# A change to a kernel

A Trainium2 kernel in raw Bass. Each change is traced through the code before it is run; then its result is given, and at the end why.

## The inputs

From the reference program:

~~~python
kernel_name = 'mk_gnn_preln_d4_gnn_r8_bb0fb2'
~~~

The reference program's inputs, by name, type and shape:

~~~text
x: float32 [6250, 128]
src: int32 [100000]
dst: int32 [100000]
edge_attr_128: float32 [100000, 128]
L0_gnn_W: float32 [128, 128]
L0_gnn_att_src: float32 [128]
L0_gnn_att_dst: float32 [128]
L0_gnn_bias: float32 [128]
L1_gnn_Wq: float32 [4, 128, 128]
L1_gnn_Wk: float32 [4, 128, 128]
L1_gnn_gamma: float32 [512]
L1_gnn_beta: float32 [512]
L1_gnn_Wr: float32 [512, 128]
L1_gnn_br: float32 [512]
L1_gnn_Wo: float32 [128, 512]
L1_gnn_bo: float32 [128]
L2_gnn_W_node: float32 [128, 128]
L2_gnn_b_node: float32 [128]
L2_gnn_W_e1: float32 [128, 128]
L2_gnn_b_e1: float32 [128]
L2_gnn_W_e2: float32 [128, 128]
L2_gnn_b_e2: float32 [128]
L2_gnn_W_fc1: float32 [128, 128]
L2_gnn_b_fc1: float32 [128]
L2_gnn_W_fc2: float32 [128, 128]
L2_gnn_b_fc2: float32 [128]
L3_gnn_W1: float32 [128, 256]
L3_gnn_b1: float32 [256]
L3_gnn_W2: float32 [256, 128]
L3_gnn_b2: float32 [128]
~~~

## The kernel

This version passes the check below. Parts that the changes do not touch are left out, as marked.

~~~python
from contextlib import ExitStack
import numpy as np
import concourse.bass as bass
from concourse import mybir
P = 128
C = 8
RING = 4
RING0 = 24
OVER_HT = 6
SHARED = 8
RING1 = 10
RING2 = 8
ROUND, GATHERED = 7, 4
# ... lines 14 to 39 left out
ds = bass.ds
# ... lines 41 to 51 left out
    def __init__(self, eng, sem, before=0):
        self.eng, self.sem, self.before, self.n = eng, sem, before, 0
    def add(self, ins):
        ins.then_inc(self.sem, 1)
        self.n += 1
        return ins
# ... lines 58 to 193 left out
def norm_phase(nc, k, m, name, table=None, x_from=None, x_kept=None, early=None, measured=True, product=None):
# ... lines 195 to 198 left out
    with ExitStack() as ctx:
# ... lines 200 to 216 left out
        def wait_rows(eng, g):
            if g in by_vector:
                eng.wait_ge(h_vector, by_vector.index(g) + 1)
            else:
                eng.wait_ge(h_scalar, G4 * (by_scalar.index(g) + 1))
        with nc.Block() as block:
# ... lines 223 to 318 left out
            def _(sp):
# ... lines 320 to 324 left out
                if early is not None:
                    sp.dma_start(m.src_idx[:], k.dram["src_tl"]).then_inc(early.idx_loaded, 16)
# ... lines 327 to 617 left out
def steps(eng, k, w, count, body, ring=RING):
    full = count // ring
    with eng.Fori(0, full) as i:
        for j in range(ring):
            body(lambda d, i=i, j=j: At(k, w, i, j + d, ring))
    for j in range(count % ring):
        body(lambda d, j=j: At(k, w, full, j + d, ring))
# ... lines 625 to 628 left out
def skewed(eng, count, place, slots, period=4):
    full = max(0, (count - 4) // period)
    def ends(first, last):
        for i in range(first, last):
            for offset, body in slots:
                if 0 <= i + offset < count:
                    body(place(0, i + offset))
    ends(-2, 2)
    if full:
        with eng.Fori(0, full) as turn:
            for i in range(2, 2 + period):
                for offset, body in slots:
                    body(place(turn, i + offset))
    ends(2 + period * full, count + 2)
def woven(eng, count, place, slots_of, period, before=None):
    full = (count - 4) // period
    def position(turn, i):
# ... lines 646 to 648 left out
        for offset, body in slots_of(None if plain else j):
            if offset is None:
                body(group)
            elif not isinstance(turn, int) or 0 <= i + offset < count:
                body(place(turn, i + offset))
# ... lines 654 to 662 left out
def over_chunks(eng, k, wide, body, ring=RING):
    if not wide:
        steps(eng, k, None, k.NC, lambda at: body(at(0)), ring)
    else:
        with eng.Fori(0, k.NW) as w:
            steps(eng, k, w, k.NC, lambda at: body(at(0)))
# ... lines 669 to 703 left out
def clear_bank(pe, m, bank, count, span=CW):
    pe.matmul(bank[:, 0:count * span], m.zeros[:], m.zeros[:, 0:span].unsqueeze(1).to_broadcast([1, count, span]), start=True, stop=False)
PARTS = 4
def wait_rows(eng, landed, uses):
    for part in landed:
        eng.wait_ge(part, uses * (16 * C // len(landed)))
def gather_part(pool, rows, idx, landed, table, q):
    per = C // len(landed)
    for t in range(q * per, (q + 1) * per):
        pool.indirect_dma_start(rows[:, t, :], None, table, bass.IndirectOffsetOnAxis(ap=idx[:, t:t + 1], axis=0)
                                ).then_inc(landed[q], 16)
def gather_chunk(pool, rows, idx, landed, table):
    for q in range(len(landed)):
        gather_part(pool, rows, idx, landed, table, q)
def gather_paced(pool, rows, idx, landed, table, turn, seen, ahead=None):
    parts = len(landed)
    for q in range(parts):
# ... lines 721 to 726 left out
        gather_part(pool, rows, idx, landed, table, q)
def gather_behind(pool, rows, idx, landed, table, seen, marks):
    per = C // (len(marks) + 1)
    for q in range(len(marks) + 1):
# ... lines 731 to 734 left out
        for t in range(q * per, (q + 1) * per):
            pool.indirect_dma_start(rows[:, t, :], None, table, bass.IndirectOffsetOnAxis(ap=idx[:, t:t + 1], axis=0)
# ... lines 737 to 739 left out
def copy_indices(pool, m, turn, b, count, ready):
    pool.tensor_copy(m.idx[b][:, 0:count * C], m.src_idx[:, ds(turn * (RING * C), count * C)]).then_inc(ready, 1)
def early_semaphores(nc, name):
    early = Names()
    early.gathered = [[nc.alloc_semaphore(f"{name}gathered{r}_{q}") for q in range(PARTS)] for r in range(RING1)]
    early.idx_ready = nc.alloc_semaphore(name + "idx_ready")
    early.idx_seen = nc.alloc_semaphore(name + "idx_seen")
    early.all = sum(early.gathered, []) + [early.idx_ready, early.idx_seen]
    return early
def early_rows(nc, name, rows, begun):
    early = Names()
    early.rows, early.begun = rows, begun
    early.gathered = [[nc.alloc_semaphore(f"{name}gathered{r}")] for r in range(len(rows))]
    early.idx_loaded, early.dst_loaded = nc.alloc_semaphore(name + "idx_loaded"), nc.alloc_semaphore(name + "dst_loaded")
    early.hT_kept = nc.alloc_semaphore(name + "hT_kept")
    early.all = sum(early.gathered, []) + [early.idx_loaded, early.dst_loaded, early.hT_kept]
    return early
def gather_straight(pool, k, m, early, table, first, count):
    over_hT = (RING0 - OVER_HT - 2) * C
    for n in range(first, min(first + count, len(early.rows) * C)):
        if n == over_hT:
            pool.wait_ge(early.hT_kept, 64)
        pool.indirect_dma_start(early.rows[n // C][:, n % C, :], None, table,
                                bass.IndirectOffsetOnAxis(ap=m.src_idx[:, n:n + 1], axis=0)).then_inc(early.gathered[n // C][0], 16)
def first_turn(pool, k, m, early, table):
    copy_indices(pool, m, 0, 0, turn_size(k, 0), early.idx_ready)
    pool.wait_ge(early.idx_ready, 1)
    pool.sem_inc(early.idx_seen, 1)
    for r in range(turn_size(k, 0)):
        gather_paced(pool, m.rows[r], m.idx[0][:, r * C:(r + 1) * C], early.gathered[r], table, 0, early.idx_seen,
                     early.gathered[r - 1] if r else None)
def gather_windows_of_ring(pool, k, m, s, table):
    for landed in s.gathered[0:RING]:
        wait_rows(pool, landed, 1)
        pool.sem_inc(s.idx_seen, 1)
    def chunk_rows(at):
        idx = s.idx[0][:, at.r * C:(at.r + 1) * C]
        pool.wait_ge(s.agg_ready, at.n + 1)
        pool.sem_inc(s.idx_seen, 1)
        pool.tensor_copy(idx, m.src_idx[:, ds(at.chunk * C, C)]).then_inc(s.idx_ready, 1)
        pool.wait_ge(s.idx_ready, at.n + 1)
        pool.sem_inc(s.idx_seen, 1)
        gather_chunk(pool, s.rows[at.r], idx, s.gathered_w[at.r], table)
    over_chunks(pool, k, True, chunk_rows)
def gather_ring(pool, k, m, s, table, begun, marks):
# ... lines 785 to 787 left out
    def copy(turn, b, count):
        pool.tensor_copy(s.idx[b][:, 0:count * C], m.src_idx[:, ds(turn * (ring * C), count * C)]).then_inc(s.idx_ready, 1)
    def one_turn(turn, b, first, count, following):
        pool.wait_ge(s.idx_ready, turn + 1)
        pool.sem_inc(s.idx_seen, 1)
        for r in range(first, count):
            if first == 0:
                pool.wait_ge(s.agg_ready, turn * ring + (r + 1 + RING - ring))
                pool.sem_inc(s.idx_seen, 1)
            if r == count - 1 and following:
                copy(turn + 1, 1 - b, following)
            if first == 0:
                gather_behind(pool, s.rows[r], s.idx[b][:, r * C:(r + 1) * C], s.gathered[r], table, s.idx_seen, marks(turn * ring, r - ring))
            else:
                gather_paced(pool, s.rows[r], s.idx[b][:, r * C:(r + 1) * C], s.gathered[r], table, turn, s.idx_seen,
                             s.gathered[r - 1] if r else None)
# ... lines 804 to 811 left out
def gather_by_window(pool, k, m, s, table):
    if s.early is not None:
        for landed in s.early.gathered:
            wait_rows(pool, landed, 1)
            pool.sem_inc(s.idx_seen, 1)
    def chunk_rows(at):
        idx = m.idx[0][:, at.r * C:(at.r + 1) * C]
        pool.wait_ge(s.rows_free[at.r], at.turn + 1)
        pool.sem_inc(s.idx_seen, 1)
        pool.tensor_copy(idx, m.src_idx[:, ds(at.chunk * C, C)]).then_inc(s.idx_ready, 1)
        pool.wait_ge(s.idx_ready, at.n + 1)
        pool.sem_inc(s.idx_seen, 1)
        gather_chunk(pool, m.rows[at.r], idx, s.gathered_w[at.r], table)
    over_chunks(pool, k, True, chunk_rows)
def gather_in_order(pool, k, m, s, table):
    first = 0 if s.early is None else 1
    idx_ready = s.idx_ready if s.early is None else s.early.idx_ready
    turns = -(-k.NC // RING)
    def one_turn(turn, b, count, ahead):
        pool.wait_ge(idx_ready, turn + 1)
        pool.sem_inc(s.idx_seen, 1)
        for r in range(count):
            pool.wait_ge(s.rows_free[r], turn + 1)
            pool.sem_inc(s.idx_seen, 1)
            if r == count - 1 and ahead:
                copy_indices(pool, m, turn + 1, 1 - b, ahead, idx_ready)
            gather_paced(pool, m.rows[r], m.idx[b][:, r * C:(r + 1) * C], s.gathered[r], table, turn, s.idx_seen,
                         s.gathered[r - 1] if r else None)
    if first == 0:
        copy_indices(pool, m, 0, 0, turn_size(k, 0), idx_ready)
# ... lines 842 to 848 left out
def gather_long_ring(pool, k, m, s, table, marks):
# ... lines 850 to 852 left out
    def copy(turn, b, count):
        pool.tensor_copy(s.idx[b][:, 0:count * C], m.src_idx[:, ds(turn * (ring * C), count * C)]).then_inc(s.idx_ready, 1)
    def one_turn(turn, b, count, following):
        pool.wait_ge(s.idx_ready, turn)
        pool.sem_inc(s.idx_seen, 1)
        for r in range(count):
            pool.wait_ge(s.rows_free[r % shared], (turn - 1) * (ring // shared) + (r // shared + 2))
            pool.sem_inc(s.idx_seen, 1)
            if r == count - 1 and following:
                copy(turn + 1, 1 - b, following)
            gather_behind(pool, s.rows[r], s.idx[b][:, r * C:(r + 1) * C], s.gathered[r], table, s.idx_seen, marks(turn * ring, r - ring))
# ... lines 864 to 870 left out
def gather_freed(pool, k, m, s, table, marks):
# ... lines 872 to 874 left out
    def copy(turn, b, count):
        pool.tensor_copy(s.idx[b][:, 0:count * C], m.src_idx[:, ds(turn * (ring * C), count * C)]).then_inc(s.idx_ready, 1)
    def one_turn(turn, b, count, following, first=False):
        pool.wait_ge(s.idx_ready, turn + 1)
        pool.sem_inc(s.idx_seen, 1)
        for r in range(count):
            pool.wait_ge(s.rows_free[r], turn + 1)
            pool.sem_inc(s.idx_seen, 1)
            if r == count - 1 and following:
                copy(turn + 1, 1 - b, following)
            if first:
                gather_paced(pool, s.rows[r], s.idx[b][:, r * C:(r + 1) * C], s.gathered[r], table, turn, s.idx_seen,
                             s.gathered[r - 1] if r else None)
            else:
                gather_behind(pool, s.rows[r], s.idx[b][:, r * C:(r + 1) * C], s.gathered[r], table, s.idx_seen, marks(turn * ring, r - ring))
# ... lines 890 to 899 left out
def arrived(s, at):
    return (s.gathered if at.w is None else s.gathered_w)[at.r]
def edge_resources(nc, m, ctx, name, onehots=2, early=None, onehot_width=CW):
# ... lines 903 to 910 left out
    s.gathered = [[sem(f"gathered{b}_{q}") for q in range(PARTS)] for b in range(RING)] if early is None else early.gathered
    s.gathered_w = s.gathered if early is None else [[sem(f"gathered_w{b}")] for b in range(RING)]
    s.idx_ready, s.idx_seen = sem("idx_ready"), sem("idx_seen")
    s.agg_ready, s.agg_free, s.added = sem("agg_ready"), sem("agg_free"), sem("added")
# ... lines 915 to 920 left out
    at = s.onehot[b] if len(s.onehot) == 2 else s.onehot[0]
# ... lines 922 to 933 left out
def attention_edges(nc, k, m, acc, ad, early):
    STEPS = C + 7
    with ExitStack() as ctx:
# ... lines 937 to 949 left out
        s.idx = [sb(f"idx{b}", [P, len(s.rows) * C], I32) for b in range(2)]
        with nc.Block() as block:
# ... lines 952 to 967 left out
            def _(v):
# ... lines 969 to 973 left out
                def path(wide):
                    W = CW if wide else W_NARROW
                    weights = weights_of[wide]
                    if wide:
                        for landed in early.gathered:
# ... lines 979 to 1002 left out
                    def add(at):
                        S = span_of(wide)
                        cols = ds(chunk_window(v, k, m, at), S)
                        v.wait_ge(s.agg_ready, at.n + 1)
                        for n, (window, part) in enumerate(((acc[:, 0, cols], slice(0, P)), (acc[0:HALF, 1, cols], slice(0, HALF)),
                                                            (acc[HALF:P, 1, cols], slice(HALF, P)))):
                            v.tensor_tensor(window, window, agg[at.b][part, n * S:(n + 1) * S], ALU.add).then_inc(s.added, 1)
                        v.wait_ge(s.added, 3 * at.n + 3)
                        v.sem_inc(s.agg_free, 1)
                        v.sem_inc(s.rows_free[at.r], 1)
# ... lines 1013 to 1038 left out
class Round:
    def __init__(self, number, half, static):
        self.n, self.b, self.half, self.static = number, number % 2 if static else None, half, static
def rounds_of(k):
    count = k.NC // ROUND
    return count, k.NC - count * ROUND
def over_rounds(eng, k, body):
    count, rest = rounds_of(k)
    assert count > LEAD + 2 and rest <= GATHERED and LEAD % 2 == 0
    loops = (count - 1 - LEAD) // 2
    for n in range(LEAD):
        body(Round(n, n // 2, True))
    with eng.Fori(0, loops) as i:
        for b in range(2):
            at = Round(i * 2 + (LEAD + b), i + LEAD // 2, False)
            at.b = b
            body(at)
    for n in range(LEAD + 2 * loops, count):
        body(Round(n, n // 2, True))
def plan_counts(v, k, m, planned, tile_first, tile_last, plan, fit):
    T = rounds_of(k)[0] * ROUND * C
# ... lines 1060 to 1069 left out
    at = tile_first.bitcast(F32)
# ... lines 1071 to 1086 left out
    ch.step(v.tensor_scalar(whole_no, m.src_idx[:], P - 1, None, ALU.bitwise_and))
    ch.step(v.tensor_copy(m.low[:], whole_no))
    ch.step(v.tensor_scalar(whole_no, m.src_idx[:], 7, None, ALU.logical_shift_right))
# ... lines 1090 to 1097 left out
def mixed_sum_edges(nc, k, m, name, table, x_to):
    NB = -(-k.N // P)
    rows_of = table[0:NB * P, :]
    GATHER = GATHERED
    L = (ROUND - GATHER) * C
# ... lines 1103 to 1107 left out
    rounds, rest = rounds_of(k)
    shares = [NB * 3 * n // (L - 1) for n in range(L)]
    LAG = LEAD - 1
    woven_count = rounds - LAG
    NORM = G4 + 7
    whole_by = lambda n: max(ROUND * (n - 1) + GATHER - 1, ROUND * (n - 1) + GATHER if SHARES // 2 * SHARE >= C else 0)
    assert all(PER_GROUP * (n - LAG + 1) <= whole_by(n) for n in range(LAG, rounds))
    assert GATHER % 2 == 0 and rest == 0 and woven_count <= woven_groups(k)
    assert max(banks[n + 1] - banks[n] for n in range(SHARE)) * SHARE_COLS <= 512
    with ExitStack() as ctx:
# ... lines 1118 to 1123 left out
        more = [sb(f"rows{n}", [P, C, P], F32) for n in range(2 * GATHER - RING)]
# ... lines 1125 to 1142 left out
        idx = [sb(f"idx{b}", [P, GATHER * C], I32) for b in range(2)]
# ... lines 1144 to 1150 left out
        s.gathered = [[sem(f"gathered{b}_{q}") for q in range(PARTS)] for b in range(len(slots))]
        s.gathered_w = s.gathered
        s.idx_ready, s.idx_seen = sem("idx_ready"), sem("idx_seen")
        s.agg_ready, s.agg_free, s.added = sem("agg_ready"), sem("agg_free"), sem("added")
# ... lines 1155 to 1167 left out
        late_y = lambda g: (agg[1], out_ps[rounds % 2])[g % 2]
        with nc.Block() as block:
            @block.sync
            def _(sp):
                groups = lambda of, g: of.rearrange("(n p) d -> p n d", p=P)[:, g * G4:(g + 1) * G4, :]
                for i, g in enumerate(pair):
                    sp.dma_start(x_of[i][:], groups(k.dram["x_dram"], g)).then_inc(x_loaded[i], 16)
                for t, d in ((w1, k.dram["W1"]), (w2, k.dram["W2"]), (b1, k.dram["b1"]), (bias, k.dram["b2"].partition_broadcast(P))):
                    sp.dma_start(t[:], d).then_inc(weights_loaded, 16)
                for i, g in enumerate(pair):
                    sp.wait_ge(h_ready, G4 * i + blocks_of(g))
                    sp.dma_start(groups(table, g)[:, 0:blocks_of(g), :], node_h[i].rearrange("p (b d) -> p b d", d=P)[:, 0:blocks_of(g), :]
                                 ).then_inc(table_stored, 16)
                for i, g in enumerate(pair):
                    sp.wait_ge(node_added, i + 1)
                    sp.dma_start(groups(k.dram["x_dram"], g), x_of[i][:]).then_inc(x_stored, 16)
                sp.wait_ge(x_stored, 32)
                for g in range(2):
                    sp.dma_start(x_of[g][:], groups(k.dram["x_dram"], g)).then_inc(x_loaded[g], 16)
                for g in range(k.NG):
                    sp.wait_ge(y_added, g + 2)
                    sp.dma_start(groups(x_to, g), x_of[g % 2][:]).then_inc(x_kept, 16)
                    if g + 2 < k.NG:
                        sp.wait_ge(x_kept, 16 * (g + 1))
                        sp.dma_start(x_of[g % 2][:], groups(k.dram["x_dram"], g + 2)).then_inc(x_loaded[g % 2], 16)
                sp.wait_ge(x_kept, 16 * k.NG)
                sp.wait_ge(weights_loaded, 64)
                sp.wait_ge(table_stored, 32)
            @block.gpsimd
            def _(pool):
                pool.iota(number_i, [[1, COLS]], base=0, channel_multiplier=0).then_inc(number_ready, 1)
                pool.wait_ge(table_stored, 32)
                def gather_round(at):
                    for j in range(GATHER):
                        r = GATHER * at.b + j
                        ahead = s.gathered[r - 1] if j else None
                        pool.wait_ge(s.rows_free[r], at.half + 1)
                        pool.sem_inc(s.idx_seen, 1)
                        if at.static and at.n < 2:
                            first = (at.n * ROUND + j) * C
                            gather_paced(pool, slots[r], m.src_idx[:, first:first + C], s.gathered[r], rows_of, at.half, s.idx_seen, ahead)
                        else:
                            if j == 0:
                                pool.wait_ge(s.idx_ready, at.n - 1)
                                pool.sem_inc(s.idx_seen, 1)
# ... lines 1213 to 1232 stand in the diff
                def relu(g, half, z):
                    act.wait_ge(z_ready, 2 * g + (half + 1))
                    if half == 0:
                        act.wait_ge(y_ready, g + 1)
                    act.activation(mid[:, half, 0:z.shape[1]], z, ACT.Relu, bias=b1[:, half:half + 1]).then_inc(mid_ready, 1)
                def node_lows():
                    for n, (func, scale, bias) in enumerate(((ACT.Abs, 1.0, 0.0), (ACT.Exp, -1.0, 0.0), (ACT.Ln, 1.0, 1.0))):
                        for i, g in enumerate(pair):
                            cols = slice(0, blocks_of(g) * P)
                            if n == 0:
                                act.wait_ge(node_z_ready, i + 1)
                            else:
                                act.wait_ge(node_low_ready, 2 * (n - 1) + i + 1)
                            act.activation(node_low[i][:, cols], (node_low if n else node_z)[i][:, cols], func, bias=bias, scale=scale).then_inc(node_low_ready, 1)
                def node_rows():
                    for i, g in enumerate(pair):
                        act.wait_ge(norm_chain, (i + 1) * NORM)
                        act.activation(node_rstd[:, i, :], node_mv[:, i, :, 1], ACT.Ln, bias=m.eps[:]).then_inc(log_ready, 1)
                        act.wait_ge(log_ready, i + 1)
                        act.activation(node_rstd[:, i, :], node_rstd[:, i, :], ACT.Exp, scale=-0.5).then_inc(rstd_ready, 1)
                    for i, g in enumerate(pair):
                        act.wait_ge(node_shift_ready, i + 1)
                        for b in range(blocks_of(g)):
                            act.activation(node_h[i][:, b * P:(b + 1) * P], x_of[i][:, b, :], ACT.Relu,
                                           bias=node_shift[:, i, b:b + 1], scale=node_rstd[:, i, b:b + 1]).then_inc(h_ready, 1)
                def narrow():
                    def keep(n, b, t):
                        share, bank = t // SHARE, t % SHARE
                        blocks = slice(banks[bank], banks[bank + 1])
                        place = count_ps[bank][:, 0:(banks[bank + 1] - banks[bank]) * SHARE_COLS]
                        act.wait_ge(counted, n * L + (t + 1 + SHARE))
                        act.activation(counts[b][:, blocks, share * SHARE_COLS:(share + 1) * SHARE_COLS],
                                       place.rearrange("p (n w) -> p n w", w=SHARE_COLS), ACT.Copy).then_inc(count_free, 1)
                    def body(at):
                        if at.static and at.n == 0:
                            act.wait_ge(parted, 10)
                            act.wait_ge(product_ready, 6)
                            act.wait_ge(table_stored, 32)
                        else:
                            act.wait_ge(products, at.n)
                        for t in range(L):
                            if not (at.static and at.n == rounds - 1):
                                keep(at.n + 1, 1 - at.b, t)
                            if t in (13, 16) and not (at.static and at.n < LAG):
                                relu(at.n - LAG, t // 16, agg[1][:])
# ... lines 1278 to 1282 left out
                    over_rounds(act, k, body)
# ... lines 1284 to 1295 left out
            def _(v):
# ... lines 1297 to 1365 left out
                def wide_path():
                    def make(at):
                        onehot_of(v, m, s, at.chunk, at.w, at.b)[1].then_inc(onehot_ready, 1)
                    def add(at):
                        window = acc[:, ds(chunk_window(v, k, m, at), CW)]
                        v.wait_ge(s.agg_ready, at.n + 1)
                        v.tensor_tensor(window, window, agg[at.b][:, 0:CW], ALU.add).then_inc(s.added, 1)
                        v.wait_ge(s.added, at.n + 1)
                        v.sem_inc(s.agg_free, 1)
                        v.sem_inc(s.rows_free[at.r], 1)
                    v.sem_inc(s.agg_free, 2)
                    for step in (node_take, node_bias, node_middle, node_to_x, node_shifts, node_turned):
                        step()
                    v.wait_ge(product_taken, 6)
                    v.wait_ge(weights_loaded, 64)
                    over_chunks_lagged(v, k, True, make, add, lambda w: next_window(v, m, windows, w))
                    late_groups(0, k.NG)
                def narrow():
                    def hots(n, t, first=False):
                        tile = n * (ROUND * C) + (GATHER * C + t)
                        if t % SHARE == 0 and not (first and t == 0):
                            v.wait_ge(counted, n * L + t)
                        q = t % HOTS
                        if t % SHARE == 0:
                            v.tensor_tensor(low_hot[q // SHARE][:], number_b[:].unsqueeze(1).to_broadcast([P, SHARE, P]),
                                            m.low[:, ds(tile, SHARE)].unsqueeze(2).to_broadcast([P, SHARE, P]), ALU.is_equal).then_inc(hot_ready, 1)
                        v.tensor_scalar(key_hot[q][:], number[:, 0:NB * SHARE_WIDTH[q % SHARE]], m.key[:, ds(tile, 1)], None,
                                        ALU.is_equal).then_inc(hot_ready, 1)
                    def make(n, j):
                        chunk = n * ROUND + j
                        v.tensor_tensor(place_hot[j % 2][:].rearrange("p (t w) -> p t w", w=W_NARROW),
                                        m.iota_f[:, 0:W_NARROW].unsqueeze(1).to_broadcast([P, C, W_NARROW]),
                                        m.place_f[:, ds(chunk * C, C)].unsqueeze(2).to_broadcast([P, C, W_NARROW]),
                                        ALU.is_equal).then_inc(placed_ready, 1)
                    def add(n, b, j):
                        g = n * GATHER + j
                        base = v.value_load(m.base_i[0:1, ds((n * ROUND + j) * C, 1)], min_val=0, max_val=k.N - 1)
                        window = acc[:, ds(base, SPAN)]
                        v.wait_ge(s.agg_ready, g + 1)
                        v.tensor_tensor(window, window, agg[0][:, 0:SPAN], ALU.add).then_inc(s.added, 1)
                        v.wait_ge(s.added, g + 1)
                        v.sem_inc(s.agg_free, 1)
                        v.sem_inc(s.rows_free[GATHER * b + j], 1)
                    def windows_of(n, b, half):
                        v.wait_ge(products, n + 1)
                        for i in range(half * SHARES // 2, (half + 1) * SHARES // 2):
                            base = v.value_load(m.base_i[0:1, ds((n * ROUND + GATHER) * C + i * SHARE, 1)], min_val=0, max_val=k.N - 1)
# ... lines 1413 to 1418 stand in the diff
                        for t in range(L):
                            if t == 1 and not second:
                                add(n - 1, 1 - b, 2)
                            if t == 2:
                                make(n, 0)
                            if t == 5 and not (at.static and n < LEAD):
# ... lines 1425 to 1430 stand in the diff
                                windows_of(n - 1, 1 - b, 0 if t == 10 else 1)
                            if t == 12:
                                add(n, b, 0)
                            if t == 13:
                                make(n, 2)
                            if t == 20:
                                add(n, b, 1)
                            if t == 21:
                                make(n, 3)
                            if not (at.static and n == rounds - 1):
                                hots(n + 1, t)
                    v.sem_inc(window_added, 2 * SHARES)
                    v.sem_inc(s.agg_free, 1)
                    node_take()
                    node_bias()
                    for t in range(L):
                        hots(0, t, True)
                        if t == 0:
                            node_middle()
                        if t == SHARE - 1:
                            node_to_x()
                            node_shifts()
                        if t == 7:
                            node_turned()
                        if t == 9:
                            node_parts()
                    v.wait_ge(product_taken, 6)
                    v.wait_ge(weights_loaded, 64)
                    over_rounds(v, k, body)
                    b = rounds % 2
# ... lines 1461 to 1469 stand in the diff
            def _(pe):
                def node_first():
                    for i, g in enumerate(pair):
                        count = blocks_of(g) * P
                        pe.matmul(out_ps[i][:, 0:count], wf1[:], acc[:, g * GN:g * GN + count], start=True, stop=True).then_inc(product_ready, 1)
                def node_second():
                    for i, g in enumerate(pair):
                        pe.wait_ge(product_taken, i + 1)
                        pe.wait_ge(node_mid_ready, i + 1)
                        for b in range(blocks_of(g)):
                            cols = slice(b * P, (b + 1) * P)
                            ins = pe.matmul(out_ps[i][:, cols], node_mid[i][:, cols], wf2[:], start=True, stop=True)
                        ins.then_inc(product_ready, 1)
                def node_turn():
                    for i, g in enumerate(pair):
                        pe.wait_ge(product_taken, 2 + i + 1)
                        pe.wait_ge(h_ready, G4 * i + blocks_of(g))
                        for b in range(blocks_of(g)):
                            cols = slice(b * P, (b + 1) * P)
                            ins = pe.transpose(out_ps[i][:, cols], node_h[i][:, cols], m.ident[:])
                        ins.then_inc(product_ready, 1)
                def z_product(g, half, z):
                    pe.matmul(z, w1[:, half * P:(half + 1) * P], acc[:, ds(g * GN, z.shape[1])], start=True, stop=True).then_inc(z_ready, 1)
                def y_product(g, y, count=G4):
                    pe.wait_ge(mid_ready, 2 * g + 2)
                    for q in range(count):
                        cols = slice(q * P, (q + 1) * P)
                        for half in range(2):
                            ins = pe.matmul(y[:, cols], mid[:, half, cols], w2[:, half, :], start=(half == 0), stop=(half == 1))
                    ins.then_inc(y_ready, 1)
                def late_group(g, between=lambda: None):
                    if g >= 2:
                        pe.wait_ge(mid_ready, 2 * g - 2)
                    pe.wait_ge(y_added, g)
                    for half in range(2):
                        z_product(g, half, late_z(g, half))
                    between()
                    y_product(g, late_y(g), blocks_of(g))
                def wide_path():
                    node_first()
# ... lines 1510 to 1522 left out
                    pe.wait_ge(s.added, k.NW * k.NC)
# ... lines 1524 to 1526 left out
                def narrow():
                    def sums(n, half, b, j):
                        g, r, bank = n * GATHER + j, GATHER * b + j, agg[0]
                        rel = bases_of(pe, nc, k, m.rel_i, n * ROUND + j, None, SPAN - W_NARROW)
                        pe.wait_ge(s.agg_free, g + 1)
                        clear_bank(pe, m, bank, 1, SPAN)
                        wait_rows(pe, s.gathered[r], half + 1)
# ... lines 1534 to 1558 left out
                    def begin(n, b):
                        pe.wait_ge(count_free, n * L + (L + SHARE))
                        pe.wait_ge(window_added, n * SHARES + SHARES)
                    def body(at):
                        n, b = at.n, at.b
                        start_up = at.static and n == 0
                        if start_up:
                            pe.wait_ge(parted, 10)
                            pe.wait_ge(product_taken, 6)
                        for t in range(L):
                            if not (at.static and n == rounds - 1):
                                build(n + 1, t)
                            if t == 0 and not start_up:
                                sums(n - 1, at.half - 1 + b, 1 - b, GATHER - 1)
                            if t == 1:
                                begin(n, b)
                            if t >= 1:
                                multiply(n, b, shares[t - 1], shares[t])
                            if t in (6, 12, 18):
                                sums(n, at.half, b, t // 6 - 1)
                            if t in (13, 16, 20) and not (at.static and n < LAG):
                                g = n - LAG
                                if t == 13:
                                    pe.wait_ge(window_added, n * SHARES + (SHARES + SHARES // 2))
                                    pe.wait_ge(y_added, g + 1)
                                    z_product(g, 0, agg[1][:])
                                if t == 16:
                                    pe.wait_ge(mid_ready, 2 * g + 1)
                                    z_product(g, 1, agg[1][:])
                                if t == 20:
                                    y_product(g, agg[1])
                    pe.sem_inc(counted, SHARE)
                    pe.sem_inc(count_free, SHARE)
                    node_first()
                    node_second()
                    for t in range(L):
                        build(0, t)
                        if t == SHARE - 1:
                            node_turn()
                    pe.wait_ge(weights_loaded, 64)
# ... lines 1599 to 1604 stand in the diff
                both_paths(pe, m, lambda wide: wide_path() if wide else narrow(), m.fits_i)
def split_rows(v, parted, before, rows, left, parts):
    ch = Chain(v, parted, before)
    ch.step(v.tensor_copy(parts[0], rows))
    ch.step(v.tensor_tensor(left, rows, parts[0], ALU.subtract))
    ch.step(v.tensor_copy(parts[1], left))
    ch.step(v.tensor_tensor(left, left, parts[1], ALU.subtract))
    ch.step(v.tensor_copy(parts[2], left))
def filter_edges(nc, k, m, acc, table):
    E = C * P
    SETUP = 15
    with ExitStack() as ctx:
        s, sb, sem = edge_resources(nc, m, ctx, "e2_")
        more = [sb(f"rows{r}", [P, C, P], F32) for r in range(RING2 - RING)]
        s.rows = m.rows + [rows[:] for rows in more]
        s.rows_free += [sem(f"rows_free{r}") for r in range(RING, RING2)]
        s.gathered += [[sem(f"gathered{r}_{q}") for q in range(PARTS)] for r in range(RING, RING2)]
        s.idx = [sb(f"idx{b}", [P, RING2 * C], I32) for b in range(2)]
        two = lambda n: [sb(f"{n}{b}", [P, E], F32) for b in range(2)]
        w1, w2, b1 = sb("w1", [P, P], F32), sb("w2", [P, P], F32), sb("b1", [P, 1], F32)
        b2, b2_part, b2_sum = sb("b2", [3, P], F32), sb("b2_part", [3, P], BF16), sb("b2_sum", [3, P], F32)
        b2_parts, ones_b = sb("b2_parts", [3, G4, P], BF16), sb("ones_b", [3, P], BF16)
        edge, low1, low2, filt1, message = two("edge"), two("low1_"), two("low2_"), two("filt1_"), two("message")
        soft = sb("soft", [P, E], F32)
        neg_b1, shift1 = sb("neg_b1", [P, 1], F32), sb("shift1", [P, 3], F32)
        z1 = ctx.enter_context(nc.psum_tensor("e2_z1", [P, E], F32))
        z2 = [ctx.enter_context(nc.psum_tensor(f"e2_z2_{b}", [P, E], F32)) for b in range(2)]
        agg = [ctx.enter_context(nc.psum_tensor(f"e2_agg{n}", [P, 512], F32)) for n in range(2)]
        wf1, wf2, bf1, bf2 = m.node_weights
        node_z, node_top, node_low = [sb("node_z", [P, GN], F32)], [sb("node_top", [P, GN], F32)], [sb("node_low", [P, GN], F32)]
        node_mid, node_h = node_top, [sb("node_h", [P, G4, P], F32)]
        node_stats, node_mv = sb("node_stats", [P, G4, 6], F32), sb("node_mv", [P, 2, G4, 2], F32)
        node_rstd, node_shift = sb("node_rstd", [P, 2, G4], F32), sb("node_shift", [P, 2, G4], F32)
        node_loaded, x_loaded, x_stored = sem("node_loaded"), sem("x_loaded"), sem("x_stored")
        biased, node_z_ready, node_top_ready, node_low_chain, node_mid_ready = (
            sem(n) for n in ("biased", "node_z_ready", "node_top_ready", "node_low_chain", "node_mid_ready"))
        product_ready, product_taken, added_x, norm_chain, h_ready, h_stored = (
            sem(n) for n in ("product_ready", "product_taken", "added_x", "norm_chain", "h_ready", "h_stored"))
        NORM = G4 + 7
        PARTED = 5
        log_ready, rstd_ready, node_shift_ready = sem("log_ready"), sem("rstd_ready"), sem("node_shift_ready")
# ... lines 1646 to 1661 left out
        def weave(eng, slots_of, before=None):
# ... lines 1663 to 1666 left out
        with nc.Block() as block:
# ... lines 1668 to 1707 left out
            def _(pe):
# ... lines 1709 to 1713 left out
                def path(wide):
# ... lines 1715 to 1756 left out
                    def slots_of(j):
                        def group_step(g):
                            chunks = g * PER_GROUP + (PER_GROUP + j + 5)
                            pe.wait_ge(z1_free, min(chunks, k.NC + 1) if isinstance(g, int) else chunks)
                            if j == 1:
                                pe.wait_ge(s.added, g * PER_GROUP + (PER_GROUP + 1))
# ... lines 1763 to 1779 left out
                    pe.wait_ge(s.added, k.NC * (k.NW if wide else 1))
# ... lines 1781 to 1861 left out
            def _(v):
# ... lines 1863 to 1885 left out
                def path(wide):
# ... lines 1887 to 1908 left out
                    def add(at):
                        S = span_of(wide)
                        window = acc[:, ds(chunk_window(v, k, m, at), S)]
                        v.wait_ge(s.agg_ready, at.n + 1)
                        v.tensor_tensor(window, window, agg[at.b][:, 0:S], ALU.add).then_inc(s.added, 1)
                        v.wait_ge(s.added, at.n + 1)
                        v.sem_inc(s.agg_free, 1)
# ... lines 1916 to 1991 left out
def softmax_edges(nc, k, m, acc, shift_row, top, den, early):
    SHIFTS, LOGITS_N = 10, 6
    with ExitStack() as ctx:
        s, sb, sem = edge_resources(nc, m, ctx, "e1_", onehots=1, early=early)
        s.rows = m.rows + [m.hT[:, n * C * P:(n + 1) * C * P].rearrange("p (t d) -> p t d", d=P) for n in range(RING1 - RING)]
        s.idx = [sb(f"idx{b}", [P, RING1 * C], I32) for b in range(2)]
# ... lines 1998 to 2031 left out
        with nc.Block() as block:
# ... lines 2033 to 2146 left out
            def _(v):
# ... lines 2148 to 2153 left out
                def path(wide):
# ... lines 2155 to 2217 left out
                    def add(at):
                        base = chunk_window(v, k, m, at)
                        S = span_of(wide)
                        window, faded = acc[:, :, ds(base, S)], acc[:, :, ds(base, W)]
                        v.tensor_tensor(faded, faded, over(fade[at.b][:], [P, HEADS, W]), ALU.mult).then_inc(s.added, 1)
                        v.wait_ge(s.agg_ready, at.n + 1 + RING)
                        v.sem_inc(weights_read, 1)
                        v.wait_ge(s.added, 2 * at.n + 1)
                        v.tensor_tensor(window, window, agg[at.b][:, 0:HEADS * S].rearrange("p (h w) -> p h w", w=S), ALU.add).then_inc(s.added, 1)
                        v.wait_ge(s.added, 2 * at.n + 2)
                        v.sem_inc(s.agg_free, 1)
# ... lines 2229 to 2445 left out
def softmax_output(nc, k, m, acc, shift_row, top, den, factor, x_kept):
# ... lines 2447 to 2449 left out
    PARTS = 4
# ... lines 2451 to 2691 left out
def build(nc, k):
# ... lines 2693 to 2699 left out
    with ExitStack() as whole:
        m.src_idx = sbuf(whole, "src_idx", [P, k.T], I32)
# ... lines 2702 to 2713 left out
        m.idx = [sbuf(whole, f"idx{b}", [P, RING * C], I32) for b in range(2)]
# ... lines 2715 to 2827 left out
~~~

## The check

Each version is built for the chip and then run in the instruction-level simulator with its race detector on. The run must end, and the outputs must be finite and agree with the reference within bounds. A version can fail by a data race, a semaphore race, a deadlock, NaN or inf, wrong values, a read of memory that it has not written, or a refusal by the build. The simulator fills memory that was never written with NaN and refuses most reads of bytes that still belong to an earlier tile.

## Change 1, to the kernel above

~~~diff
--- before.py
+++ after.py
@@ -1213,20 +1213,8 @@
                             steps_of = ((11, 12, 14), (17, 18, 20), (23, 24, 26), (29, 30, 32))[j]
                             gather_behind(pool, slots[r], idx[at.b][:, j * C:(j + 1) * C], s.gathered[r], rows_of, s.idx_seen,
                                           [(counted, at.n * L + (t + 1 + SHARE - L)) for t in steps_of])
-                def copy_next(at, count):
-                    b = 1 - at.b
-                    if not (at.static and at.n < 3):
-                        for j in range(GATHER):
-                            wait_rows(pool, s.gathered[GATHER * b + j], at.half + at.b)
-                            pool.sem_inc(s.idx_seen, 1)
-                    pool.tensor_copy(idx[b][:, 0:count * C], m.src_idx[:, ds((at.n + 1) * (ROUND * C), count * C)]).then_inc(s.idx_ready, 1)
                 def narrow():
-                    def body(at):
-                        gather_round(at)
-                        if not (at.static and at.n == 0):
-                            if not (at.static and at.n == rounds - 1):
-                                copy_next(at, GATHER)
-                    over_rounds(pool, k, body)
+                    over_rounds(pool, k, gather_round)
                 both_paths(pool, m, lambda wide: gather_by_window(pool, k, m, s, rows_of) if wide else narrow(), m.fits_i)
             @block.scalar
             def _(act):
@@ -1413,6 +1401,8 @@
                             window = acc[:, ds(base, SHARE_COLS)]
                             v.wait_ge(window_added, n * SHARES + (i + 2 * SHARES))
                             v.tensor_tensor(window, window, out_ps[b][:, i * SHARE_COLS:(i + 1) * SHARE_COLS], ALU.add).then_inc(window_added, 1)
+                    def next_indices(n, b):
+                        v.tensor_copy(idx[1 - b][:], m.src_idx[:, ds((n + 1) * (ROUND * C), GATHER * C)]).then_inc(s.idx_ready, 1)
                     def body(at):
                         n, b = at.n, at.b
                         second = at.static and n == 0
@@ -1425,6 +1415,8 @@
                                 to_x(n - LEAD, b, at.half - (LEAD // 2 - 1), agg[1])
                             if t == 8 and not second:
                                 add(n - 1, 1 - b, 3)
+                                if not (at.static and n == rounds - 1):
+                                    next_indices(n, b)
                             if t == 9:
                                 make(n, 1)
                             if t in (10, 17) and not second:
@@ -1461,9 +1453,9 @@
                     add(rounds - 1, 1 - b, 2)
                     g = woven_count - 1
                     to_x(g, g % 2, g // 2 + 1, agg[1])
-                    add(rounds - 1, 1 - b, 3)
                     for half in range(2):
                         windows_of(rounds - 1, 1 - b, half)
+                    add(rounds - 1, 1 - b, 3)
                     late_groups(woven_count, k.NG)
                 both_paths(v, m, lambda wide: wide_path() if wide else narrow(), m.fits_i)
             @block.tensor
@@ -1599,6 +1591,7 @@
                     over_rounds(pe, k, body)
                     sums(rounds - 1, (rounds - 1) // 2, (rounds - 1) % 2, GATHER - 1)
                     pe.wait_ge(window_added, (rounds + 2) * SHARES)
+                    pe.wait_ge(s.added, rounds * GATHER)
                     for g in range(woven_count, k.NG):
                         late_group(g)
                 pe.sem_inc(y_ready, 1)
~~~

### Trace

1. The diff in order.
 - Hunk 1 (Pool): removes `copy_next`, with its `wait_rows` on `s.gathered`, its copy into `idx[b]` and its increment of `s.idx_ready`. `narrow` becomes `over_rounds(pool, k, gather_round)`.
 - Hunk 2 (Vector): adds `next_indices(n, b)`, which copies 32 columns of `m.src_idx` into `idx[1 - b]` and increments `s.idx_ready`.
 - Hunk 3 (Vector): calls it at t == 8, after `add(n - 1, 1 - b, 3)`, except in round 0 and in the last round.
 - Hunk 4 (Vector, tail): `add(rounds - 1, 1 - b, 3)` moves behind both `windows_of` calls. It touches `acc`, `agg[0]`, `s.added`, `s.agg_free` and `rows_free`.
 - Hunk 5 (PE, tail): adds `pe.wait_ge(s.added, rounds * GATHER)`.

2. Count of `idx_ready`. Pool waits `pool.wait_ge(s.idx_ready, at.n - 1)` at j == 0 for rounds from 2 on. Vector's body 1 gives 1, body 2 gives 2, body n gives n. Round 2 needs 1, which is body 1's copy for round 2. Round 3 needs 2, from body 2. The last round needs rounds-2, from body rounds-2, and body rounds-1 copies nothing. The call sits under `not second`, and `second` is `at.static and n == 0`, so body 0 copies nothing. Every wait has its increment. All increments in the narrow path come from Vector's in-order queue, and the wide path's Pool increments are on the other branch of `both_paths`. No different increment can meet a wait.

3. Slot parity. Body 1 has b = 1 and writes `idx[0]`. Round 2 has b = 0 and reads `idx[at.b]`, that is `idx[0]`. Body 2 writes `idx[1]` for round 3. In the dynamic loop `at.b` is a Python 0 or 1, with LEAD even, so parity holds. Columns: body 1 copies from 2*56 = 112, for 32; the old code copied from `(at.n + 1) * (ROUND * C)`, also for 32. The last copy starts at (rounds-1)*56 and ends 24 columns before the end, since `rest == 0`. `idx[b]` is [P, 32], so `[:]` matches.

4. Does the removed wait leave `idx` open to overwriting? The old waits held the copy until the gathers of the round in `idx[1 - b]` had landed. In body 3, `next_indices` writes `idx[0]`, last read by round 2's gathers. Just before it runs `add(2, 0, 3)`, which waits `s.agg_ready` for 12. That count comes from PE sums of round 2, and each such `sums` first executes `wait_rows(pe, s.gathered[r], half + 1)` over all parts. Earlier adds of round 2 (t = 12, t = 20, then t = 1) waited the same way for chunks 0 to 2. A full DMA increment means the data has landed, as the Trainium skill's DMA page states, so the index reads are over too. The exact `agg_ready` increment is in lines left out, but `add` rests on it to read `agg[0]`. The overwrite is ordered through PE and Vector.

5. Other effects of the removed waits. They also kept Pool from running ahead: after issuing round n, it waited for round n-1 to land before round n+1. The `idx_ready` wait of round n+1 now needs Vector's body n at t = 8, which again follows the landing of round n-1. The bound on outstanding gathers is kept. Reuse of `gathered[r]` and `slots[r]` is gated by `pool.wait_ge(s.rows_free[r], at.half + 1)`, unchanged. `idx_seen` loses increments; no printed line waits on it.

6. Can the later copy make a cycle? Round n+1's gathers need Vector body n, t = 8. That needs `add(n-1, ., 3)`, hence PE's `sums(n - 1, ..., GATHER - 1)` at t = 0 of body n, hence round n-1's gathers only. Vector's earlier steps in that body are `add(n-1, ., 2)`, `make(n, 0)`, `to_x` for an older group and hots; none needs round n+1 rows. PE first needs round n+1 at t = 6 of body n+1. The marks of round n+1 are counts `(n+1)*L + (t+1+SHARE-L)`, met by `build(n, t)` in PE's body n-1, already past. In body 1, `add(0, 1 - b, 3)` needs round 0, which was gathered straight from `m.src_idx`. No cycle closes.

7. Legality of the new copy: int32 to int32, SBUF to SBUF, on Vector. The Vector page says integers pass through fp32 and are exact below 2^24; the indices are node rows, also cut with `P - 1` and a shift by 7 into NB blocks of a table. They are far below that. The `idx_ready` increment sits on the copy itself, so Pool sees completed bytes. Port sharing with GpSimd costs only time.

8. Tail on Vector. `windows_of(rounds - 1, ...)` waits `products` at rounds, reached by PE's last body, which needs nothing from `add(rounds-1, ., 3)`. PE's following `sums` waits `agg_free` at rounds*4: 1 initially plus rounds*4-1 adds through chunk 2. It is met before the moved add, which then waits `agg_ready` at rounds*4. No hang.

9. Does the moved add read `acc` while the last window add is in flight? `windows_of` waits before each of its adds but not after the final one. Next come `value_load` and `wait_ge(s.agg_ready, ...)`, then the add on `acc[:, ds(base, SPAN)]`. The skill says Vector's queue is FIFO, yet a same-engine read-after-write needs a wait. The semaphore does not order these two. Overlap decides: the add covers chunk 3 of the last round, the last share the end of chunk 6, more than two 1024-edge chunks later in the window order. Chunks 4 and 5 lie under shares whose adds were each waited for by the next. Body has a nearer pair: the last share of round n-1 at t = 17 and `add(n, b, 1)` at t = 20, two chunks apart, though hots lie between. SPAN, SHARE_COLS and the bases are in lines left out, so overlap is neither shown nor excluded; it stays the open risk.

10. Tail on PE. Formerly the final `window_added` of (rounds+2)*SHARES implied the add, which came earlier on Vector. Now the add follows, and PE's `late_group` reads `acc`. `s.added` starts at 0 and reaches rounds*4 after g = rounds*4-1, exactly `rounds * GATHER`. This wait also covers `agg[0]`, read by the add. `y_added` and `to_x` keep their places, and woven groups read `acc` under waits in `body` that did not move.

11. Weighing. The riskiest new access is Vector's write of `idx[1 - b]` under possible gathers; `v.wait_ge(s.agg_ready, g + 1)` in `add(n - 1, 1 - b, 3)` closes it through PE's `wait_rows`. The late read of `acc` is closed by the new `s.added` wait. The only thing left is a possible same-engine overlap in step 9, which distance makes unlikely. The forecast is a pass; should it fail, a data race in the tail is the likeliest form.

Verdict before the run: it passes the check (chance of passing: 82 in 100).

### Result

The version passed the check.

## Why change 1 passed

A near version failed with a data race:

~~~text
RaceCondition: Single-core race (core 0)
WRITE(m_hT) without proper synchronization with prior op READ(m_hT) which is PE instruction #14075, but this WRITE is only synchronized with PE instructions through #14073.
Prior Instruction I-39411 :  PE Matmult out=[dt.float32@e3_count3_set:[[512, 128], [1, 512]]] in=[dt.float32@m_hT_set+5632:[[6656, 128], [1, 512]], dt.float32@e3_w1_set+128:[[256, 128], [1, 128]]] start_tensor_calc=True stop_tensor_calc=True tile_size=(128, 128) tile_position=(0, 0)  update:S[e3_z_ready]++1
[cut]
~~~

From that version to this one:

~~~diff
--- before.py
+++ after.py
@@ -1592,4 +1592,5 @@
                     sums(rounds - 1, (rounds - 1) // 2, (rounds - 1) % 2, GATHER - 1)
                     pe.wait_ge(window_added, (rounds + 2) * SHARES)
+                    pe.wait_ge(s.added, rounds * GATHER)
                     for g in range(woven_count, k.NG):
                         late_group(g)
~~~

The easiest place to break was the tail. Vector now runs `add(rounds - 1, 1 - b, 3)` behind both `windows_of` calls, so PE's `pe.wait_ge(window_added, (rounds + 2) * SHARES)` no longer implies that this add has written `acc`. In the old order it did, because the add ran first and waited for its own `s.added`.

The new `pe.wait_ge(s.added, rounds * GATHER)` closes this. The final add has g = rounds * 4 - 1 and brings `s.added`, one increment per narrow add, to rounds * 4. The late groups read `acc` only after that.

The near version lacks exactly that line. Its message names a PE matmul reading `m_hT` from column 5632 = 11 * 512, with `e3_w1` from column 128 and output in `e3_count3`. That fits `z_product` of half 1 in a late group, since woven products write `agg[1]`. The unsynchronized write is not named; the moved add is likely. The message gives the rule: a write must be synchronized with the earlier read.

The index copy is kept safe by `v.wait_ge(s.agg_ready, g + 1)` in `add(n - 1, 1 - b, 3)`, behind PE's `wait_rows(pe, s.gathered[r], half + 1)`.

The trace in hindsight. Step 10 decided it: it saw that the late groups lost their cover and that the new wait restores it.

Step 6 is false in "met by `build(n, t)` in PE's body n-1, already past". L is (7 - 4) * 8 = 24, while the marks use t up to 32. The marks with t = 24, 26, 29, 30 and 32 need `build(n + 1, 0)` to `build(n + 1, 8)`, in PE's body n. These still need no gather of round n+1, so no cycle follows.

Step 9 left the overlap of the last window add and the moved add open; the checker reported no race there. Steps 4, 6 and 8 take the increments of `agg_ready`, `counted` and `products` from lines left out.

When an accumulate into a shared buffer is moved behind the increments another engine waits on, check that this engine gets a wait that covers the moved instruction, such as one on its own semaphore with its exact final count, before it reads the buffer.
